# A change to a kernel

A Trainium2 kernel in raw Bass. Each change is traced through the code before it is run; then its result is given, and at the end why.

## The inputs

From the reference program:

~~~python
kernel_name = 'mk_adj_resnorm_d2_adj_r2_8f942a'
_drawn_inputs = setup_inputs
def setup_inputs(seed: int=0):
    np.random.seed(seed)
    _w = jnp.asarray
    def _rec_inputs():
        import jax
        import jax.numpy as jnp
        _gk = jax.random.key(seed)
        x = -0.000929 + 1 * jax.random.normal(jax.random.fold_in(_gk, 1), (8192, 128), jnp.float32)
        _a = jax.random.bernoulli(jax.random.fold_in(_gk, 2), 0.000244141, (8192, 8192))
        _a = jnp.logical_or(_a, jnp.swapaxes(_a, -1, -2))
        _a = jnp.logical_or(_a, jnp.eye(8192, dtype=bool))
        _af = _a.astype(jnp.float32)
        adj = _af
        return (x, adj)
    x, adj = _rec_inputs()
    def _L0_gnn_setup():
        import jax, jax.numpy as jnp
        import numpy as np
        N = 4096
        F_IN = 128
        H = 2
        DH = 64
        NEG = -1000000000.0
        key = jax.random.key(seed)
        k1, k2, k3, k4, k5 = jax.random.split(key, 5)
        node_features = jax.random.normal(k1, (N, F_IN), dtype=jnp.float32)
        adj = (jax.random.uniform(k2, (N, N)) < 32.0 / N).astype(jnp.float32)
        adj = jnp.maximum(adj, jnp.eye(N, dtype=jnp.float32))
        W = jax.random.normal(k3, (H, F_IN, DH), dtype=jnp.float32) * 0.1
        a_self = jax.random.normal(k4, (H, DH), dtype=jnp.float32) * 0.1
        a_neigh = jax.random.normal(k5, (H, DH), dtype=jnp.float32) * 0.1
        bias = jnp.zeros((H * DH,), dtype=jnp.float32)
        return {'node_features': node_features, 'adj_matrix': adj, 'W': W, 'a_self': a_self, 'a_neigh': a_neigh, 'bias': bias}
    _L0_gnn_all = _L0_gnn_setup()
    _L0_gnn_in = {k: v for k, v in _L0_gnn_all.items() if k in ('W', 'a_self', 'a_neigh', 'bias')}
    del _L0_gnn_all
    def _L1_gnn_setup():
        import jax, jax.numpy as jnp
        import numpy as np
        N, D = (4096, 128)
        EDGE_PROB = 0.005
        COS_EPS = 1e-08
        key = jax.random.key(seed)
        kx, ka = jax.random.split(key)
        x = jax.random.normal(kx, (N, D), dtype=jnp.float32)
        adj = (jax.random.uniform(ka, (N, N)) < EDGE_PROB).astype(jnp.float32)
        return {'t': jnp.float32(0.0), 'x': x, 'adj': adj, 'alpha': jnp.float32(0.5), 'beta': jnp.float32(1.0)}
    _L1_gnn_all = _L1_gnn_setup()
    _L1_gnn_in = {k: v for k, v in _L1_gnn_all.items() if k in ('t', 'alpha', 'beta')}
    del _L1_gnn_all
    return {'x': x, 'adj': adj, 'L0_gnn_W': _L0_gnn_in['W'], 'L0_gnn_a_self': _L0_gnn_in['a_self'], 'L0_gnn_a_neigh': _L0_gnn_in['a_neigh'], 'L0_gnn_bias': _L0_gnn_in['bias'], 'L1_gnn_t': _L1_gnn_in['t'], 'L1_gnn_alpha': _L1_gnn_in['alpha'], 'L1_gnn_beta': _L1_gnn_in['beta']}
def setup_inputs(seed=0):
    import zlib
    import numpy as np
    out = dict(_drawn_inputs(seed))
    spreads = {'L0_gnn_bias': (0.0, 0.1)}
    factors = {}
    for name, (base, spread) in spreads.items():
        noise = np.random.default_rng([zlib.crc32(name.encode()), seed]).standard_normal(out[name].shape)
        drawn = base * np.exp(spread * noise) if base else spread * noise
        out[name] = jnp.asarray(drawn.astype(out[name].dtype))
    for name, factor in factors.items():
        out[name] = (out[name] * factor).astype(out[name].dtype)
    return out
~~~

## The kernel

This version passes the check below. Parts that the changes do not touch are left out, as marked.

~~~python
from contextlib import ExitStack
import concourse.bass as bass
from concourse import mybir
from concourse.alu_op_type import AluOpType as ALU
ACT = mybir.ActivationFunctionType
F32 = mybir.dt.float32
F16 = mybir.dt.float16
I32 = mybir.dt.int32
U32 = mybir.dt.uint32
BF16 = mybir.dt.bfloat16
AX_X = mybir.AxisListType.X
RMAX = bass.bass_isa.ReduceOp.max
P = 128
LN_EPS = 1e-5
NORM_FLOOR = 1e-8
SPLIT = 4096.0
def graph_layers_kernel(nc, x, adj, W, a_self, a_neigh, bias, t_in, alpha, beta, out):
    N, D = x.shape
    H, _, DH = W.shape
    NT = N // P
    GB = 4
    GW = GB * P
    NG = N // GW
    CJ = 4
    RING = 4
    CYC = CJ * RING
    TURNS = NT // CYC
    WC = D + H
    VC = 3 * WC + 1
    XC = 2 * D + 2
    DC = 2 * D
    AC = DC + D + 1
    AHEAD = 3
    SB = 4
    NE = 4
    NH = 4
    QT = 4
    NQ = NT // QT
    BITS = 16
    WPT = P // BITS
    NW = NT * WPT
    LEVELS = 3
    SLOTS = 16
    SELF = SLOTS
    ROW = D + 2
    STEPS = (8, 10, 12, SLOTS)
    NGB = 2 * QT
    DQ = 4
    NDQ = 4
    LINKS0 = 52
    LINKS1 = 12
    LINKS_A, LINKS_B = 17, 8
    assert NW <= 512 and NGB * (NT // NGB) == NT
    assert D == P and H * DH == D and NG * GW == N and TURNS * CYC == NT and NG % 2 == 0
    adj_chunks = adj.rearrange("(c t p) (g w) -> g c p t w", t=CJ, p=P, w=GW)
    scratch = nc.dram_tensor("scratch_rows", (N, ROW), F32, kind="Internal").ap()
# ... lines 57 to 59 left out
    with ExitStack() as ctx:
        def sb(name, shape, dt):
            return ctx.enter_context(nc.sbuf_tensor(name, shape, dt))
        def sem(name):
            return ctx.enter_context(nc.semaphore(name))
        psum = ctx.enter_context(nc.psum_tensor("psum", [P, 8, 512], F32))
# ... lines 66 to 69 left out
        TABLE = NT * (VC + 1) // 2
        arena = sb("arena", [P, TABLE + N], F32)
        V = arena[:, 0:TABLE].bitcast(BF16).rearrange("p (t c) -> p t c", c=VC + 1)
# ... lines 73 to 75 left out
        LISTS = NGB * SLOTS * ROW
        rows = arena[:, 0:LISTS].rearrange("p (b s c) -> p b s c", b=NGB, s=SLOTS)
        at = [LISTS]
        def carve(n, dt=F32):
            at[0] += n
            assert LISTS >= TABLE and at[0] <= TABLE + N
            piece = arena[:, at[0] - n:at[0]]
            return piece if dt == F32 else piece.bitcast(dt)
# ... lines 84 to 93 left out
        G = wide[:].rearrange("p (t c) -> p t c", c=WC)
        xsplit = wide[:].bitcast(F16)[:, 0:NT * XC].rearrange("p (t c) -> p t c", c=XC)
        PROD = SLOTS * D
        prod = [wide[:, i * PROD:(i + 1) * PROD].rearrange("p (s d) -> p s d", d=D) for i in range(2)]
        DIAG = DQ * P
# ... lines 99 to 101 left out
        SL = QT * (SLOTS + 1)
# ... lines 103 to 130 left out
        counts = sb("counts", [P, NT + 1], F32)
        most = sb("most", [P, NT + 1], F32)
        steps = sb("steps", [P, NT + 1], I32)
        due = sb("due", [P, NT], F32)
        due_i = sb("due_i", [P, NT], I32)
        degree = sb("degree", [P, NT], F32)
        node_q = sb("node_q", [P, GB], F32)
        sm = sb("sm", [P, 40], F32)
        shorts = sm[:, 38:39]
        smax, negmax = sm[:, 0:H], sm[:, 2:2 + H]
        alpha_t, beta_t = sm[:, 4:5], sm[:, 5:6]
        neg_beta, neg_abs, c0 = sm[:, 6:7], sm[:, 7:8], sm[:, 8:9]
        beta_scale, sig, neg_sig, n_c0, sig_s = sm[:, 9:10], sm[:, 10:11], sm[:, 11:12], sm[:, 12:13], sm[:, 13:14]
        mean, ss, var, rstd, nn = (sm[:, 16 + 4 * i:20 + 4 * i] for i in range(5))
        gmax = sm[:, 36:36 + H]
        dx_f = (ta, tb)
        unit_f = (tc[:], u[:, :, 0:D])
        rden = sb("rden", [P, GB, H], F32)
        mhalf = sb("mhalf", [P, GB], F32)
        x_in = [sem(f"x_in{k}") for k in range(4)]
        w_in = sem("w_in")
        a_in = sem("a_in")
        bias_in = sem("bias_in")
        ab_in = sem("ab_in")
        chunk_in = [sem(f"chunk_in{s}") for s in range(RING)]
        chunk_free = sem("chunk_free")
        consts = sem("consts")
        ids_ready = sem("ids_ready")
        wx_ready = sem("wx_ready")
        xT_ps = sem("xT_ps")
        xT_sb = sem("xT_sb")
        h_ps = sem("h_ps")
        h_sb = sem("h_sb")
        smax_ready = sem("smax_ready")
        gmax_ready = sem("gmax_ready")
        negmax_ready = sem("negmax_ready")
        e_ready = sem("e_ready")
        eh_ready = sem("eh_ready")
        part_hi = sem("part_hi")
        rest1 = sem("rest1")
        part_mid = sem("part_mid")
        table_ready = sem("table_ready")
        scal_ready = sem("scal_ready")
        scal_exp = sem("scal_exp")
        sums_ready = sem("sums_ready")
        sums_free = sem("sums_free")
        elu_in = sem("elu_in")
        elu_exp = sem("elu_exp")
        var_ready = sem("var_ready")
        rstd_ready = sem("rstd_ready")
        norm_in = sem("norm_in")
        norm_pow = sem("norm_pow")
        x1_ready = sem("x1_ready")
        words_ready = sem("words_ready")
        words_free = sem("words_free")
        words_sb = sem("words_sb")
        words_used = sem("words_used")
        rows_ready = sem("rows_ready")
        rows_stored = sem("rows_stored")
        x1_hi = sem("x1_hi")
        x1_lo = sem("x1_lo")
        all_norms = sem("all_norms")
        unit_f32 = sem("unit_f32")
        unit_ps = sem("unit_ps")
        unit_hi_ready = sem("unit_hi_ready")
        unit_ready = sem("unit_ready")
        dx_f32 = sem("dx_f32")
        dx_hi_ready = sem("dx_hi_ready")
        dx_ready = sem("dx_ready")
        total_ps = sem("total_ps")
        total_read = sem("total_read")
        score_ps = sem("score_ps")
        score_exp = sem("score_exp")
        edge_ready = sem("edge_ready")
        hi_ready = sem("hi_ready")
        lo_ready = sem("lo_ready")
        split_free = sem("split_free")
        acc_ready = sem("acc_ready")
        diff_summed = sem("diff_summed")
        u_free = sem("u_free")
        att_copied = sem("att_copied")
        out_ready = sem("out_ready")
        stored = sem("stored")
        row_free = sem("row_free")
        dis_ready = sem("dis_ready")
        dve_chain = sem("dve_chain")
        dve_chain1 = sem("dve_chain1")
        wait_carrier = sem("wait_carrier")
        counted = sem("counted")
        counts_max = sem("counts_max")
        chosen = sem("chosen")
        gather_start = sem("gather_start")
        gathered = [sem(f"gathered{i}") for i in range(NGB)]
        index_ready = sem("index_ready")
        index_used = sem("index_used")
        cos_ready = sem("cos_ready")
        cos_exp = sem("cos_exp")
        coef_ready = sem("coef_ready")
        diag_ready = sem("diag_ready")
        diag_used = sem("diag_used")
        tile_done = sem("tile_done")
        total32_ps = sem("total32_ps")
        total32_read = sem("total32_read")
        near_read = sem("near_read")
        g_var = sem("g_var")
        g_rstd = sem("g_rstd")
        g_out = sem("g_out")
        g_stored = sem("g_stored")
        g_out_free = sem("g_out_free")
        acc = psum[:, 0:GB, :]
        block = ctx.enter_context(nc.Block())
        @block.sync
        def _(sp):
            sp.dma_start(Wx[:, 0:D].rearrange("p (h d) -> p h d", h=H),
                         W.rearrange("h f d -> f h d")).then_inc(w_in, 16)
            sp.dma_start(a_bc[:], a_neigh.rearrange("h d -> (h d)").partition_broadcast(P)).then_inc(a_in, 16)
            sp.dma_start(alpha_t, alpha.rearrange("a b -> (a b)").partition_broadcast(P)).then_inc(ab_in, 16)
            sp.dma_start(beta_t, beta.rearrange("a b -> (a b)").partition_broadcast(P)).then_inc(ab_in, 16)
            for k in range(4):
                sp.dma_start(nodes[:, k * (NT // 4):(k + 1) * (NT // 4), 0:D], x_quarters[k]).then_inc(x_in[k], 16)
            sp.wait_ge(wx_ready, 1)
            sp.dma_start(bias_bc[:], bias.partition_broadcast(P)).then_inc(bias_in, 16)
            def load_chunks(layer):
                with sp.Fori(0, NG) as g:
                    with sp.Fori(0, TURNS) as turn:
                        for s in range(RING):
                            sp.wait_ge(chunk_free, layer * NG * TURNS * RING + (g * TURNS + turn) * RING + s + 1)
                            sp.dma_start(ring[:, s], adj_chunks[g, turn * RING + s]).then_inc(chunk_in[s], 16)
            load_chunks(0)
            sp.wait_ge(chosen, 1)
            dense = sp.value_load(steps[0:1, NT:NT + 1], min_val=0, max_val=1)
            with sp.If(dense > 0):
                load_chunks(1)
            with sp.Else():
                with sp.Fori(0, NQ) as q:
                    sp.wait_ge(g_out, q + 1)
                    sp.dma_start(out_groups[q], tb[:]).then_inc(g_stored, 16)
                    sp.wait_ge(g_stored, q * 16 + 16)
                    sp.sem_inc(g_out_free, 1)
            sp.nop()
        @block.gpsimd
        def _(pool):
            pool.memset(mhalf[:], -0.5).then_inc(consts, 1)
            pool.memset(ones16[:], 1.0).then_inc(consts, 1)
            pool.memset(zeros[:], 0.0).then_inc(consts, 1)
            pool.memset(ident[:], 0.0).then_inc(consts, 1)
            pool.wait_ge(consts, 4)
            pool.affine_select(out=ident[:], in_=ident[:], compare_op=ALU.not_equal, fill=1.0, base=0,
                               pattern=[[-1, P]], channel_multiplier=1).then_inc(consts, 1)
            pool.memset(bits[:], 0.0).then_inc(consts, 1)
            for r in range(BITS):
                pool.wait_ge(consts, 6 + r)
                pool.affine_select(out=bits[:], in_=bits[:], compare_op=ALU.not_equal, fill=float(2 ** r), base=-r,
                                   pattern=[[-BITS, WPT]], channel_multiplier=1).then_inc(consts, 1)
            pool.iota(due_i[:], pattern=[[P, NT]], base=1, channel_multiplier=1).then_inc(ids_ready, 1)
            pool.wait_ge(smax_ready, 1)
            pool.partition_all_reduce(gmax, smax, P, RMAX).then_inc(gmax_ready, 1)
            with pool.Fori(0, NG) as g:
                tiles = bass.ds(g * GB, GB)
                pool.wait_ge(var_ready, g + 1)
                pool.tensor_tensor(rstd, var, mhalf[:, 0:GB], ALU.pow).then_inc(rstd_ready, 1)
                pool.tensor_tensor(dis[:, tiles], deg[:, tiles], mhalf[:, 0:GB], ALU.pow).then_inc(dis_ready, 1)
                pool.wait_ge(norm_in, g + 1)
                pool.tensor_tensor(rnorm[:, tiles], norm2[:, tiles], mhalf[:, 0:GB], ALU.pow).then_inc(norm_pow, 1)
            pool.wait_ge(counted, 1)
            pool.partition_all_reduce(most[:], counts[:], P, RMAX).then_inc(counts_max, 1)
            pool.wait_ge(chosen, 1)
            dense = pool.value_load(steps[0:1, NT:NT + 1], min_val=0, max_val=1)
            with pool.If(dense > 0):
                with pool.Fori(0, NQ // 2) as q2:
                    for b in range(2):
                        tiles = bass.ds((q2 * 2 + b) * QT, QT)
                        pool.wait_ge(unit_ps, q2 * 2 + 1)
                        pool.tensor_tensor(unit_f[b], nodes[:, tiles, 0:D],
                                           rnorm[:, tiles].unsqueeze(2).broadcast_to([P, QT, D]),
                                           ALU.mult).then_inc(unit_f32, 1)
                with pool.Fori(0, NG) as g:
                    pool.wait_ge(var_ready, g + NG + 1)
                    pool.tensor_tensor(rstd, var, mhalf[:, 0:GB], ALU.pow).then_inc(rstd_ready, 1)
                    pool.wait_ge(out_ready, g + 1)
                    pool.dma_start(out_groups[g], tb[:]).then_inc(stored, 16)
                    pool.wait_ge(stored, g * 16 + 16)
                    pool.sem_inc(row_free, 1)
                pool.wait_ge(stored, 16 * NG)
            with pool.Else():
                def gather(q, half):
                    pool.wait_ge(index_ready, q + 1)
                    for b in range(QT):
                        def take(s):
                            c = b * SLOTS + s
                            pool.indirect_dma_start(
                                rows[:, half * QT + b, s, :], None, scratch,
                                bass.IndirectOffsetOnAxis(ap=index_q[:, half, c:c + 1], axis=0),
                                bounds_check=N - 1, oob_is_err=False).then_inc(gathered[half * QT + b], 16)
                        taken = pool.value_load(steps[0:1, bass.ds(q * QT + b, 1)], min_val=STEPS[0], max_val=SLOTS)
                        for s in range(STEPS[0]):
                            take(s)
                        for lo, hi in zip(STEPS, STEPS[1:]):
                            with pool.If(taken > lo):
                                for s in range(lo, hi):
                                    take(s)
                        pool.nop()
                def near_pow(q):
                    pool.wait_ge(g_var, q + 1)
                    pool.tensor_tensor(rstd, var, mhalf[:, 0:GB], ALU.pow).then_inc(g_rstd, 1)
                pool.wait_ge(rows_stored, 16 * NG)
                pool.wait_ge(gather_start, 1)
                gather(0, 0)
                gather(1, 1)
                with pool.Fori(0, NQ // 2 - 1) as q2:
                    for half in range(2):
                        pool.wait_ge(diag_used, (q2 * 2 + half + 1) * QT * SLOTS // DQ + NDQ)
                        gather(q2 * 2 + half + 2, half)
                        near_pow(q2 * 2 + half)
                near_pow(NQ - 2)
                near_pow(NQ - 1)
            pool.nop()
        @block.scalar
        def _(act):
            with act.Fori(0, NQ // 2) as q2:
                act.wait_ge(h_ps, q2 * 2 + 1)
                for b in range(2):
                    act.wait_ge(xT_ps, q2 * 2 + b + 1)
                    act.activation(xT[:, b, :], psum[:, b, :], ACT.Copy).then_inc(xT_sb, 1)
            act.wait_ge(scal_ready, 1)
            act.activation(c0, neg_abs, ACT.Exp).then_inc(scal_exp, 1)
            act.activation(sig, alpha_t, ACT.Exp, scale=-1.0).then_inc(scal_exp, 1)
            act.wait_ge(negmax_ready, 1)
            for h in range(H):
                act.activation(G[:, :, D + h], G[:, :, D + h], ACT.Exp, bias=negmax[:, h:h + 1]).then_inc(e_ready, 1)
            for k in range(TURNS):
                tiles = slice(k * CYC, (k + 1) * CYC)
                act.wait_ge(eh_ready, k + 1)
                act.activation(V[:, tiles, 0:WC], G[:, tiles, :], ACT.Copy).then_inc(part_hi, 1)
                act.wait_ge(rest1, k + 1)
                act.activation(V[:, tiles, WC:2 * WC], G[:, tiles, :], ACT.Copy).then_inc(part_mid, 1)
            with act.Fori(0, NG) as g:
                tiles = bass.ds(g * GB, GB)
                act.wait_ge(sums_ready, g + 1)
                act.wait_ge(words_used, g + 1)
                for b in range(GB):
                    act.activation(words[:, b, 0:NW], psum[:, GB + b, 0:NW], ACT.Copy).then_inc(words_free, 1)
                act.wait_ge(elu_in, g + 1)
                act.activation(tb[:], tb[:], ACT.Exp).then_inc(elu_exp, 1)
                act.wait_ge(rows_ready, g + 1)
                act.dma_start(scratch_groups[g], nodes[:, tiles, :]).then_inc(rows_stored, 16)
            act.wait_ge(chosen, 1)
            dense = act.value_load(steps[0:1, NT:NT + 1], min_val=0, max_val=1)
            def exp_scores(bank, n):
                act.wait_ge(score_ps, n + 1)
                act.activation(psum[:, GB + bank, :], psum[:, GB + bank, :], ACT.Exp, bias=neg_abs,
                               scale=beta_scale).then_inc(score_exp, 1)
            with act.If(dense > 0):
                with act.Fori(0, NQ) as q:
                    tiles = bass.ds(q * QT, QT)
                    act.activation(xsplit[:, tiles, 0:D], nodes[:, tiles, 0:D], ACT.Copy,
                                   scale=SPLIT).then_inc(x1_hi, 1)
                with act.Fori(0, NQ // 2) as q2:
                    for b in range(2):
                        q = q2 * 2 + b
                        act.wait_ge(dx_f32, q + 1)
                        act.activation(dx[:, bass.ds(q * QT, QT), 0:D], dx_f[b][:], ACT.Copy,
                                       scale=SPLIT).then_inc(dx_hi_ready, 1)
                        act.wait_ge(unit_ps, q + 2)
                        act.activation(unit_hi[:, bass.ds(q * QT * P, QT * P)], psum[:, GB + b, :], ACT.Copy,
                                       scale=SPLIT).then_inc(unit_hi_ready, 1)
                exp_scores(0, 0)
                with act.Fori(0, NG) as g:
                    with act.Fori(0, TURNS) as turn:
                        base = act.snap((g * TURNS + turn) * CYC)
                        for k in range(CYC):
                            exp_scores((k + 1) % SB, base + k + 1)
                            act.wait_ge(edge_ready, base + k + 2)
                            act.wait_ge(split_free, base + k + 1)
                            act.activation(edge_hi[:, k % NH, :], edge[:, k % NE, :], ACT.Copy).then_inc(hi_ready, 1)
                    act.wait_ge(diff_summed, g + 2)
                    act.wait_ge(u_free, g + 1)
                    act.activation(u[:, :, 0:D + 1], acc[:, :, DC:AC], ACT.Copy).then_inc(att_copied, 1)
            with act.Else():
                def near_weights(q, half):
                    act.wait_ge(cos_ready, q + 1)
                    act.activation(weight, cosine, ACT.Exp, bias=neg_abs, scale=beta_t).then_inc(cos_exp, 1)
                    act.wait_ge(coef_ready, q + 1)
                    for d in range(QT * SLOTS // DQ):
                        act.wait_ge(diag_used, q * (QT * SLOTS // DQ) + d + 1)
                        b, s = divmod(d * DQ, SLOTS)
                        for k in range(DQ):
                            last = act.activation(diag[d % NDQ][:, k, :], ident[:], ACT.Copy,
                                                  scale=coef[half][:, b, s + k:s + k + 1])
                        last.then_inc(diag_ready, 1)
                with act.Fori(0, NQ // 2) as q2:
                    for half in range(2):
                        near_weights(q2 * 2 + half, half)
            act.nop()
        @block.tensor
        def _(pe):
            pe.sem_inc(chunk_free, RING)
            pe.sem_inc(sums_free, GB)
            pe.sem_inc(words_free, GB)
            pe.sem_inc(diag_used, NDQ)
            pe.sem_inc(near_read, 2)
            pe.sem_inc(split_free, NH)
            for start in (h_ps, unit_ps, unit_ready, dx_ready, diff_summed, att_copied, edge_ready, lo_ready, row_free,
                          words_used, g_out_free):
                pe.sem_inc(start, 1)
            pe.wait_ge(consts, 6 + BITS)
            pe.wait_ge(wx_ready, 1)
            for q2 in range(NQ // 2):
                pe.wait_ge(x_in[q2 // 2], 16)
                for b in range(2):
                    for t in range(QT):
                        last = nc.tensor.transpose(psum[:, b, t * P:(t + 1) * P], nodes[:, (q2 * 2 + b) * QT + t, 0:D],
                                                   ident[:])
                    last.then_inc(xT_ps, 1)
                if q2:
                    pe.wait_ge(h_sb, q2 * 2)
                for b in range(2):
                    pe.wait_ge(xT_sb, q2 * 2 + b + 1)
                    for t in range(QT):
                        c = (t % 2) * 256
                        last = nc.tensor.matmul(psum[:, 2 + 2 * b + t // 2, c:c + WC],
                                                xT[:, b, t * P:(t + 1) * P], Wx[:], start=True, stop=True)
                    last.then_inc(h_ps, 1)
            pe.wait_ge(h_sb, NQ)
            def sweep(bank, cols, first):
                return nc.tensor.matmul(psum[:, bank, 0:cols], zeros[:, 0:P], zeros[:, 0:cols],
                                        start=first, stop=not first, skip_group_check=True)
            def neighbour_sums(g, turn, first):
                pe.wait_ge(table_ready, turn + 1)
                for s in range(RING):
                    pe.wait_ge(chunk_in[s], (g * TURNS + turn + 1) * 16)
                    for b in range(GB):
                        if first and s == 0:
                            pe.wait_ge(sums_free, g * GB + b + 1)
                            pe.wait_ge(words_free, g * GB + b + 1)
                        for t in range(CJ):
                            adj_ji = ring_bf[:, s, t, b * P:(b + 1) * P, 1]
                            nc.tensor.matmul(psum[:, b, 0:VC], adj_ji, V[:, turn * CYC + s * CJ + t, 0:VC],
                                             start=first and s == 0 and t == 0, stop=False, skip_group_check=True)
                            last = nc.tensor.matmul(psum[:, GB + b, bass.ds((turn * CYC + s * CJ + t) * WPT, WPT)],
                                                    adj_ji, bits[:], start=True, stop=True, skip_group_check=True)
                    last.then_inc(chunk_free, 1)
            with pe.Fori(0, NG) as g:
                neighbour_sums(g, 0, True)
                with pe.Fori(1, TURNS) as turn:
                    neighbour_sums(g, turn, False)
                for b in range(GB):
                    last = sweep(b, VC, False)
                last.then_inc(sums_ready, 1)
            pe.wait_ge(chosen, 1)
            dense = pe.value_load(steps[0:1, NT:NT + 1], min_val=0, max_val=1)
            with pe.If(dense > 0):
                pe.wait_ge(x1_lo, NG)
                pe.wait_ge(sums_free, NG * GB + GB)
                sweep(0, D, True)
                with pe.Fori(0, NQ) as q:
                    for t in range(QT):
                        for part in (0, D + 1):
                            nc.tensor.matmul(psum[:, 0, 0:D], ones16[:], xsplit[:, q * QT + t, part:part + D],
                                             start=False, stop=False, skip_group_check=True)
                sweep(0, D, False).then_inc(total_ps, 1)
                with pe.Fori(0, NQ // 2) as q2:
                    pe.wait_ge(unit_ready, q2 * 2 + 1)
                    for b in range(2):
                        pe.wait_ge(unit_f32, q2 * 2 + b + 1)
                        for t in range(QT):
                            last = nc.tensor.transpose(psum[:, GB + b, t * P:(t + 1) * P], unit_f[b][:, t, :], ident[:])
                        last.then_inc(unit_ps, 1)
                pe.wait_ge(unit_ready, NQ + 1)
                pe.wait_ge(dx_ready, NQ + 1)
                pe.wait_ge(total_read, 1)
                def scores(bank, tile, group):
                    hi_j, lo_j = (part[:, bass.ds(tile * P, P)] for part in (unit_hi, unit_lo))
                    hi_i, lo_i = (part[:, bass.ds(group * GW, GW)] for part in (unit_hi, unit_lo))
                    nc.tensor.matmul(psum[:, GB + bank, :], hi_j, hi_i, start=True, stop=False)
                    nc.tensor.matmul(psum[:, GB + bank, :], hi_j, lo_i, start=False, stop=False)
                    nc.tensor.matmul(psum[:, GB + bank, :], lo_j, hi_i, start=False, stop=True).then_inc(score_ps, 1)
                for n in range(AHEAD):
                    scores(n, n, 0)
                with pe.Fori(0, NG) as g:
                    pe.wait_ge(diff_summed, g + 1)
                    pe.wait_ge(att_copied, g + 1)
                    for b in range(GB):
                        sweep(b, AC, True)
                    with pe.Fori(0, TURNS) as turn:
                        base = pe.snap((g * TURNS + turn) * CYC)
                        next_turn = pe.snap((turn + 1) % TURNS)
                        next_group = pe.snap((g + (turn + 1) // TURNS) % NG)
                        for s in range(RING):
                            pe.wait_ge(chunk_in[s], (g * TURNS + turn + NG * TURNS + 1) * 16)
                            for t in range(CJ):
                                k = s * CJ + t
# ... lines 523 to 570 left out
        def _(dve):
            v = nc.vector
            class Chain:
                def __init__(self, sem):
                    self.sem, self.base, self.n = sem, 0, 0
                def start(self, base):
                    self.base, self.n = base, 0
                def __call__(self, ins, settle=False):
                    self.n += 1
                    ins.then_inc(self.sem, 1)
                    dve.wait_ge(self.sem, self.base + self.n)
                    if settle:
                        settled()
            def settled():
                dve.sem_inc(wait_carrier, 1)
            link = Chain(dve_chain)
            def per_tile(ap):
                return ap.unsqueeze(2).broadcast_to([P, GB, D])
            def all_tiles(ap):
                return ap.unsqueeze(1).broadcast_to([P, GB, D])
# ... lines 591 to 613 left out
            def times_e(k):
                tiles = slice(k * CYC, (k + 1) * CYC)
                h_view = G[:, tiles, 0:D].rearrange("p t (h d) -> p t h d", h=H)
                v.tensor_tensor(h_view, h_view, G[:, tiles, D:WC].unsqueeze(3).broadcast_to([P, CYC, H, DH]),
                                ALU.mult).then_inc(eh_ready, 1)
# ... lines 619 to 634 left out
            FIRST = link.n
            def centre(y, link, done):
                link(v.tensor_reduce(mean, y, AX_X, ALU.add))
                link(v.tensor_scalar(mean, mean, -1.0 / D, None, ALU.mult))
                link(v.tensor_tensor(ta[:], y, per_tile(mean), ALU.add))
                link(v.tensor_tensor(tb[:], ta[:], ta[:], ALU.mult))
                link(v.tensor_reduce(ss, tb[:], AX_X, ALU.add))
                v.tensor_scalar(var, ss, 1.0 / D, LN_EPS, ALU.mult, ALU.add).then_inc(done, 1)
# ... lines 643 to 710 left out
            def counts_deg(tiles):
                return degree[:, tiles]
            def dense_layer():
# ... lines 714 to 722 left out
                    for b in range(2):
                        q = q2 * 2 + b
                        tiles = bass.ds(q * QT, QT)
                        v.tensor_tensor(dx_f[b][:], nodes[:, tiles, 0:D],
                                        dis[:, tiles].unsqueeze(2).broadcast_to([P, QT, D]), ALU.mult).then_inc(dx_f32, 1)
                    for b in range(2):
                        q = q2 * 2 + b
                        tiles = bass.ds(q * QT, QT)
                        cols = bass.ds(q * QT * P, QT * P)
                        dve.wait_ge(dx_hi_ready, q + 1)
                        v.scalar_tensor_tensor(out=dx[:, tiles, D:DC], in0=dx_f[b][:], scalar=SPLIT, in1=dx[:, tiles, 0:D],
                                               op0=ALU.mult, op1=ALU.subtract).then_inc(dx_ready, 1)
                        dve.wait_ge(unit_hi_ready, q + 1)
                        v.scalar_tensor_tensor(out=unit_lo[:, cols], in0=psum[:, GB + b, :], scalar=SPLIT,
                                               in1=unit_hi[:, cols], op0=ALU.mult,
                                               op1=ALU.subtract).then_inc(unit_ready, 1)
                dve.wait_ge(total_ps, 1)
                v.tensor_scalar(total_bc[:], psum[:, 0, 0:D], c0, None, ALU.mult).then_inc(total_read, 1)
                dve.wait_ge(total_read, 1)
                dve.wait_ge(unit_ready, NQ + 1)
                dve.sem_inc(u_free, 1)
                link1 = Chain(dve_chain1)
                with dve.Fori(0, NG) as g:
                    with dve.Fori(0, TURNS) as turn:
                        base = dve.snap((g * TURNS + turn) * CYC)
                        def masked(k):
                            if k % CJ == 0:
                                dve.wait_ge(chunk_in[k // CJ], (g * TURNS + turn + NG * TURNS + 1) * 16)
                            if k == 0 or k >= NE:
                                dve.wait_ge(lo_ready, base + max(k - NE + 1, 0) + 1)
                            dve.wait_ge(score_exp, base + k + 1)
                            v.scalar_tensor_tensor(out=edge[:, k % NE, :], in0=psum[:, GB + k % SB, :], scalar=c0,
                                                   in1=ring[:, k // CJ, k % CJ, :], op0=ALU.subtract,
                                                   op1=ALU.mult).then_inc(edge_ready, 1)
                        masked(0)
                        for k in range(CYC):
                            if k + 1 < CYC:
                                masked(k + 1)
                            dve.wait_ge(hi_ready, base + k + 1)
                            v.tensor_tensor(edge_lo[:, k % NH, :], edge[:, k % NE, :], edge_hi[:, k % NH, :],
                                            ALU.subtract).then_inc(lo_ready, 1)
                    link1.start(dve.snap(g * LINKS1))
                    tiles = bass.ds(g * GB, GB)
                    dve.wait_ge(acc_ready, g + 1)
                    v.tensor_reduce(ta[:], acc[:, :, 0:DC].rearrange("p b (k c) -> p b c k", k=2), AX_X,
                                    ALU.add).then_inc(diff_summed, 1)
                    dve.wait_ge(att_copied, g + 2)
                    link1(v.tensor_scalar(nn, u[:, :, D], n_c0, None, ALU.add))
                    link1(v.reciprocal(nn, nn))
                    v.tensor_scalar(mean, dis[:, tiles], 1.0 / SPLIT, None, ALU.mult)
                    link1(v.tensor_scalar(nn, nn, sig_s, None, ALU.mult))
                    dve.wait_ge(row_free, g + 1)
                    v.tensor_tensor(tb[:], u[:, :, 0:D], all_tiles(total_bc[:]), ALU.add).then_inc(u_free, 1)
                    dve.wait_ge(u_free, g + 2)
                    link1(v.tensor_tensor(tb[:], tb[:], per_tile(nn), ALU.mult))
                    dve.wait_ge(diff_summed, g + 2)
                    link1(v.tensor_tensor(ta[:], ta[:], per_tile(mean), ALU.mult))
                    link1(v.tensor_tensor(ta[:], ta[:], tb[:], ALU.add))
                    link1(v.scalar_tensor_tensor(out=tc[:], in0=nodes[:, tiles, 0:D], scalar=neg_sig, in1=ta[:],
                                                op0=ALU.mult, op1=ALU.add))
                    centre(tc[:], link1, var_ready)
                    dve.wait_ge(rstd_ready, g + NG + 1)
                    v.tensor_tensor(tb[:], ta[:], per_tile(rstd), ALU.mult).then_inc(out_ready, 1)
                    assert link1.n == LINKS1, link1.n
            def gathered_layer():
                v.memset(rows[:, :, STEPS[0]:, :], 0.0)
                v.memset(ones32, 1.0).then_inc(gather_start, 1)
                near = Chain(dve_chain1)
                def next_index(q, half):
                    v.tensor_copy(index_q[:, half, :].rearrange("p (b s) -> p b s", s=SLOTS),
                                  index[:, bass.ds(q * QT, QT), :]).then_inc(index_ready, 1)
                def coefficients(q, half, base):
                    near.start(base)
                    tiles = bass.ds(q * QT, QT)
                    bufs = slice(half * QT, (half + 1) * QT)
                    c17 = coef[half]
                    for b in range(QT):
                        reach = dve.value_load(due_i[0:1, bass.ds(q * QT + b, 1)], min_val=16 * STEPS[0],
                                               max_val=16 * SLOTS * NT // NGB)
                        dve.wait_ge(gathered[half * QT + b], reach)
                        near(v.tensor_tensor(prod[b % 2], rows[:, half * QT + b, :, 0:D],
                                             nodes[:, q * QT + b, 0:D].unsqueeze(1).broadcast_to([P, SLOTS, D]),
                                             ALU.mult))
                        ins = v.tensor_reduce(cosine[:, b, 0:SLOTS], prod[b % 2], AX_X, ALU.add)
                    near(ins)
                    near(v.tensor_tensor(cosine[:, :, 0:SLOTS], cosine[:, :, 0:SLOTS], rows[:, bufs, :, D], ALU.mult))
                    near(v.tensor_tensor(cosine[:, :, SELF], norm2[:, tiles], rnorm[:, tiles], ALU.mult))
                    v.tensor_tensor(cosine, cosine, per_slot(rnorm[:, tiles]), ALU.mult).then_inc(cos_ready, 1)
                    near(v.tensor_tensor(hop[:, :, 0:SLOTS], rows[:, bufs, :, D + 1], is_slot[:, tiles, 0:SLOTS],
                                         ALU.mult))
                    near(v.tensor_scalar(hop[:, :, SELF], dis[:, tiles], 1.0, None, ALU.mult))
                    near(v.tensor_tensor(hop, hop, per_slot(dis[:, tiles]), ALU.mult))
                    dve.wait_ge(cos_exp, q + 1)
                    near(v.scalar_tensor_tensor(out=weight, in0=weight, scalar=c0, in1=is_slot[:, tiles, :],
                                                op0=ALU.subtract, op1=ALU.mult))
                    share = quotient[:, half, :]
                    near(v.tensor_reduce(share, weight, AX_X, ALU.add))
                    near(v.tensor_scalar(share, share, n_c0, None, ALU.add))
                    near(v.reciprocal(share, share))
                    near(v.tensor_scalar(share, share, sig, None, ALU.mult))
                    near(v.tensor_tensor(weight, weight, per_slot(share), ALU.mult))
                    near(v.tensor_tensor(c17, weight, hop, ALU.add))
                    v.tensor_scalar(c17[:, :, SELF], c17[:, :, SELF], sig, None, ALU.subtract).then_inc(coef_ready, 1)
                    assert near.n == LINKS_A, near.n
                def finish(q, half, base):
                    near.start(base)
                    tiles = bass.ds(q * QT, QT)
                    dve.wait_ge(g_out_free, q + 1)
                    near(v.tensor_tensor(ta[:], nodes[:, tiles, 0:D], per_tile(coef[half][:, :, SELF]), ALU.mult))
                    near(v.tensor_tensor(tb[:], all_tiles(total_bc[:]), per_tile(quotient[:, half, :]), ALU.mult))
                    near(v.tensor_tensor(ta[:], ta[:], tb[:], ALU.add))
                    dve.wait_ge(diag_used, q * (QT * SLOTS // DQ) + QT * SLOTS // DQ + NDQ)
                    v.tensor_tensor(tc[:], ta[:], psum[:, half * QT:(half + 1) * QT, 0:D], ALU.add)\
                     .then_inc(near_read, 1)
                    dve.wait_ge(near_read, q + 3)
                    centre(tc[:], near, g_var)
                    dve.wait_ge(g_rstd, q + 1)
                    v.tensor_tensor(tb[:], ta[:], per_tile(rstd), ALU.mult).then_inc(g_out, 1)
                    assert near.n == LINKS_B, near.n
                def per_slot(ap):
                    return ap.unsqueeze(2).broadcast_to([P, QT, SLOTS + 1])
                next_index(0, 0)
                next_index(1, 1)
                dve.wait_ge(total32_ps, 1)
                v.tensor_scalar(total_bc[:], psum[:, 7, 0:D], c0, None, ALU.mult).then_inc(total32_read, 1)
                dve.wait_ge(total32_read, 1)
                LINKS_AB = LINKS_A + LINKS_B
                coefficients(0, 0, 0)
                next_index(2, 0)
                with dve.Fori(0, NQ // 2 - 1) as q2:
                    for half in range(2):
                        q = q2 * 2 + half
                        base = dve.snap(q * LINKS_AB + LINKS_A)
                        coefficients(q + 1, 1 - half, base)
                        next_index((q + 3) % NQ, 1 - half)
                        finish(q, half, base + LINKS_A)
                base = (NQ - 2) * LINKS_AB + LINKS_A
                coefficients(NQ - 1, 1, base)
                finish(NQ - 2, 0, base + LINKS_A)
                finish(NQ - 1, 1, base + LINKS_AB)
            dve.wait_ge(bias_in, 16)
            v.memset(is_slot[:, :, SELF], 1.0)
            with dve.Fori(0, NG) as g:
                tiles = bass.ds(g * GB, GB)
                link.start(dve.snap(g * LINKS0 + FIRST))
                quotient_and_norm(g, tiles)
                v.tensor_copy(node_q[:], node_id[:, tiles])
                dve.wait_ge(norm_pow, g + 1)
                dve.wait_ge(dis_ready, g + 1)
                v.tensor_scalar(rnorm[:, tiles], rnorm[:, tiles], 1.0 / NORM_FLOOR, None,
                                ALU.min).then_inc(rows_ready, 1)
                list_neighbours(g, tiles)
                assert link.n == LINKS0, link.n
            link.start(NG * LINKS0 + FIRST)
            link(v.scalar_tensor_tensor(out=due[:], in0=counts[:, 0:NT], scalar=1.0, in1=degree[:], op0=ALU.add,
                                        op1=ALU.not_equal))
            v.tensor_reduce(counts[:, NT:NT + 1], due[:], AX_X, ALU.max).then_inc(counted, 1)
            dve.wait_ge(counts_max, 1)
            slots, flag = most[:, 0:NT], steps[:, NT:NT + 1]
            link(v.tensor_scalar(due[:], slots, float(STEPS[0]), float(STEPS[1] - STEPS[0]), ALU.is_gt, ALU.mult))
            link(v.tensor_scalar(due[:], due[:], float(STEPS[0]), None, ALU.add))
            for lo, hi, more in zip(STEPS[1:], STEPS[2:], (counts, degree)):
                link(v.tensor_scalar(more[:, 0:NT], slots, float(lo), float(hi - lo), ALU.is_gt, ALU.mult))
                link(v.tensor_tensor(due[:], due[:], more[:, 0:NT], ALU.add))
            v.tensor_copy(steps[:, 0:NT], due[:])
            v.tensor_copy(flag, most[:, NT:NT + 1])
            link(v.tensor_scalar(due[:], due[:], 16.0, None, ALU.mult))
            for t in range(NGB, NT, NGB):
                link(v.tensor_tensor(due[:, t:t + NGB], due[:, t:t + NGB], due[:, t - NGB:t], ALU.add))
            v.tensor_copy(due_i[:], due[:]).then_inc(chosen, 1)
            dve.wait_ge(chosen, 1)
            dense = dve.value_load(steps[0:1, NT:NT + 1], min_val=0, max_val=1)
            with dve.If(dense > 0):
                dense_layer()
            with dve.Else():
                gathered_layer()
            dve.nop()
_INS = ['x', 'adj', 'L0_gnn_W', 'L0_gnn_a_self', 'L0_gnn_a_neigh', 'L0_gnn_bias', 'L1_gnn_t', 'L1_gnn_alpha',
        'L1_gnn_beta']
def kernel(**inputs):
    import numpy as _np
    import concourse.bacc as _bacc
    from concourse import mybir as _mybir
    from concourse.bass_utils import run_bass_kernel_spmd as _run
    nc = _bacc.Bacc("TRN2", target_bir_lowering=False, num_devices=1)
    arrays, args = {}, []
    for name in _INS:
        a = _np.ascontiguousarray(inputs[name])
        if a.size == 1:
            a = a.reshape(1, 1)
        arrays[f"in_{name}_dram"] = a
        args.append(nc.dram_tensor(f"in_{name}_dram", a.shape, _mybir.dt.from_np(a.dtype), kind="ExternalInput").ap())
    out = nc.dram_tensor("out_0_dram", inputs["x"].shape, F32, kind="ExternalOutput").ap()
    graph_layers_kernel(nc, *args, out)
    r = _run(nc, [arrays], core_ids=[0])
    return r.results[0]["out_0_dram"]
~~~

## The check

Each version is built for the chip and then run in the instruction-level simulator with its race detector on. The run must end, and the outputs must be finite and agree with the reference within bounds. A version can fail by a data race, a semaphore race, a deadlock, NaN or inf, wrong values, a read of memory that it has not written, or a refusal by the build. The simulator fills memory that was never written with NaN and refuses most reads of bytes that still belong to an earlier tile. The race detector takes semaphore waits and drains, with what follows from them, as order. Queue order serves between TensorE's matmuls and transposes, except in the row-tile case below; on another engine it does not order a compute instruction's write after an earlier compute instruction's read, whatever the distance. It also counts as data races, when nothing orders them, two engines on one PSUM bank and 32-partition quadrant, reads included; two matmuls from different row tiles of one tiling mode into one bank and quadrant; and two Pool instructions in which different Q7 cores both read or both write the same 16 partitions, the cores being counted from each operand's start partition. A wait on an engine's compute instruction covers its earlier compute instructions. Most reads of SBUF or PSUM bytes last written under another tensor's name are refused, padding included.

## Change 1, to the kernel above

~~~diff
--- before.py
+++ after.py
@@ -885,7 +885,7 @@
                 link(v.tensor_scalar(more[:, 0:NT], slots, float(lo), float(hi - lo), ALU.is_gt, ALU.mult))
                 link(v.tensor_tensor(due[:], due[:], more[:, 0:NT], ALU.add))
             v.tensor_copy(steps[:, 0:NT], due[:])
-            v.tensor_copy(flag, most[:, NT:NT + 1])
+            v.memset(flag, 1)
             link(v.tensor_scalar(due[:], due[:], 16.0, None, ALU.mult))
             for t in range(NGB, NT, NGB):
                 link(v.tensor_tensor(due[:, t:t + NGB], due[:, t:t + NGB], due[:, t - NGB:t], ALU.add))
~~~

### Trace

1. The diff has one hunk. `v.tensor_copy(flag, most[:, NT:NT + 1])` becomes `v.memset(flag, 1)`. It touches `flag = steps[:, NT:NT + 1]` (int32, SBUF, [128,1]) and drops the only read of `most[:, NT]` in the printed lines. No semaphore is added or removed.

2. Legality: a VectorE memset to SBUF, 4-byte dtype, aligned. The constant is 1 for an I32 view, which is small and exact in fp32. `value_load(... max_val=1)` admits it, and `dense > 0` holds.

3. Is the flag visible before use? After the memset comes chained work on `due`, ending in `v.tensor_copy(due_i[:], due[:]).then_inc(chosen, 1)`. SP, Pool, ACT, PE and DVE all run `wait_ge(chosen, 1)` before `value_load`. A wait on that instruction covers earlier DVE ones, and `steps[:, 0:NT]` is disjoint from column NT. The order is closed. All engines read 1, so none takes a different branch.

4. Consequence: `counts[:, NT]` (did any node exceed the slot list) no longer decides. With this sparse graph the passing kernel may have chosen the gathered branch, so the dense branch may be new code for the run. It needs its own trace. Sizes: N=8192, NT=64, NG=16, CYC=16, TURNS=4, NQ=16.

5. Setup counts. `unit_ps` starts at 1. Pool waits 1, writes `unit_f[0]`, `unit_f[1]`; PE waits `unit_f32` 1 and 2; `unit_ps` becomes 2, 3; ACT waits q+2 = 2, 3. Pool's next trip waits 3. Last: q=15 gives `unit_ps` 17, as ACT asks. `unit_ready` and `dx_ready` start at 1 and gain 16 to reach 17, which PE awaits as NQ+1. No deadlock here.

6. Do ACT and DVE meet on banks 4 and 5? ACT reads `psum[:, GB + b, :]` and increments `unit_hi_ready`; DVE waits q+1 before reading. PE rewrites after `unit_ready` q2*2+1 (3 at q2=1), which includes both DVE reads. Closed.

7. Bank 0: PE waits `sums_free` 16*4+4 = 68, which starts at 4 and would need 64 from the first layer. The total is read by DVE, and `total_read` gates PE before the group sweeps. Closed as far as printed.

8. Main loop. ACT runs `exp_scores(0, 0)`, then at g=0, k=0 waits `score_ps` 2, `edge_ready` 2 (start 1 plus `masked(0)`), `split_free` 1 (start 4). Last trip: base=1008, k=15 waits `score_ps` 1025; PE's wrapped indices `next_group ... % NG` and AHEAD=3 indicate scores beyond 1024, though the inner lines are left out. DVE waits `lo_ready` 1 at k=0 (start 1), and 2 at k=4, given after k=0's `edge_lo`. No cycle.

9. Group end. `diff_summed` starts at 1; after g=0 it is 2, ACT waits 2 and `u_free` 1 (from `dve.sem_inc(u_free, 1)`), copies, and `att_copied` becomes 2, as DVE waits. PE at g=1 waits both at 2, so it overwrites banks 0–3 after both reads. Middle g=8 waits 9 and 9. ACT and DVE read the banks in turn.

10. Could `ta` be rewritten under an earlier DVE read? The read in `v.tensor_tensor(tb[:], ta[:], per_tile(rstd), ...)` precedes a whole group whose `hi_ready` waits follow ACT's waits on later DVE `edge_ready` increments; that orders the read before the next reduce. `tb` versus the output DMA: `row_free` starts at 1 and g=1 needs 2, given after `stored` 16. Closed. The chain: 7 own links plus 5 in `centre` equals `LINKS1` = 12.

11. Chunks: layer 1 waits `chunk_in[s]` at (g*4+turn+64+1)*16, starting at 1040, after layer 0's 1024; SP issues `load_chunks(1)` under the same flag. The dense `chunk_free` increment lies in left-out lines.

12. Shared memory: `arena` and `wide` are reused by `dx`, `unit_hi`, `xsplit`. ACT and DVE write after `chosen`, reached by DVE after consuming every first-layer sum; earlier PE reads of `V` are therefore finished. The `rows_stored` DMAs only read `nodes`, which printed dense lines do not write.

13. Values: both branches compute the same layer. Dense sums all edges with an fp16 hi/lo split scaled by 4096; if rows are layer-normalised over 128 entries, |x| stays below about 11.4, or 46,700, under fp16's 65504. `sig_s` and `1.0 / SPLIT` take the scale out again. The dense branch is the general one, so no neighbour is lost.

14. Left-out parts of `dense_layer`, `list_neighbours` and `quotient_and_norm` are not guessed at. The riskiest new access is each engine's load of the memset flag, closed by `wait_ge(chosen, 1)`. The forecast is a slower but correct run through the dense branch; the residual risk is in the unseen lines.

Verdict before the run: it passes the check (chance of passing: 83 in 100).

### Result

The version failed with a semaphore race.

~~~text
SemaphoreRace: The program ends on core 0 but no engine of the core is ordered after these semaphore increments. Wait for each on core 0 before the program ends (a plain Pool drain also waits for Pool's own DMAs):
  semaphore $145 rows_stored: Activation (I-1723) (incremented it to 16), Activation (I-1723) (incremented it to 32), Activation (I-1723) (incremented it to 48), 12 more, and last Activation (I-1723) (incremented it to 256)
~~~

## Trying a fix

The message says that none of the 16 increments of `rows_stored` (three listed, 12 more, the last to 256) is ordered before the program's end. They come from ScalarE's `act.dma_start(scratch_groups[g], nodes[:, tiles, :]).then_inc(rows_stored, 16)`, once per group, NG = 8192 / 512 = 16. The only printed wait, `pool.wait_ge(rows_stored, 16 * NG)`, stands in Pool's `Else`. `v.memset(flag, 1)` sends every engine down `dense > 0`, so that wait never runs, while the stores are issued before the branch. `chosen` is a VectorE increment and says nothing of their completion. A repair can supply a wait for 256 on the dense path too. Pool's dense branch already ends with the like wait on `stored`; beside it, the gathered branch stays untouched.

~~~diff
--- before.py
+++ after.py
@@ -313,4 +313,5 @@
                     pool.sem_inc(row_free, 1)
                 pool.wait_ge(stored, 16 * NG)
+                pool.wait_ge(rows_stored, 16 * NG)
             with pool.Else():
                 def gather(q, half):
~~~

Pool now reaches its end only after `rows_stored` is 256, which orders all 16 stores before the program ends. The count is reached before ScalarE even enters its branch, apart from DMA completion, and depends on nothing Pool does later, so no cycle arises. The flag stays forced to 1. The message names no other semaphore; what remains is a wrong value or race in the left-out dense lines that the end check did not show, a small risk. Chance of passing: 91 in 100.

The patched version passed the check.

The pass confirms that the missing completion wait was the fault, and that the dense branch has no other one that this check finds; the patched version was not run on a chip. The patch cures the fault: Pool ends only after the row stores have landed. The forced flag stays, and the wait, Pool's last in the dense branch, adds no order inside the dense layer. The end of ScalarE's dense branch would serve too.

## Why change 1 failed

The rule comes from the message: some engine of the core has to be ordered after every DMA's semaphore increment before the program ends. It holds even for a store whose data nobody reads later.

Before the change, Pool's wait in `Else` met it. As the unchanged kernel passed with the same dense branch, which lacked the wait, its flag copied from `most` must have selected `Else`.

Harm on a chip is unclear. The printed dense lines never read `scratch`, so no printed use makes the output depend on these stores. The Trainium skill's page "DMA: Bandwidth & Descriptors" says that only the full count shows that the data has landed.

The trace in hindsight. Step 12 met the right semaphore and dropped it: "The `rows_stored` DMAs only read `nodes`". That leaves out their write to `scratch_groups[g]`. The step asked whether the source was overwritten, not who waits for the completion.

Step 3 established that every engine takes the dense branch, and step 4 said that the branch needed its own trace, but no step listed the waits lost with `Else`. Step 10 used the dense side's `stored` only to protect `tb`. The closing `pool.wait_ge(stored, 16 * NG)`, which the patched version now pairs with the missing wait, was a printed cue that DMAs are waited for before the end.

Step 14 ranked the flag load as the riskiest access, although step 3 had closed it. It also placed the residual risk in the unseen lines, while the increment and the skipped wait are both printed. Steps 5, 8 and 10 recount correctly, but they tested progress and buffer reuse within dense work, not completion of work started before it.

To carry over. When a change forces one side of a runtime branch, list the waits on the skipped side and match them to DMA increments issued before the branch. A DMA whose only wait is on the skipped side can be left unwaited at the program's end (a plain Pool drain waits only for Pool's own DMAs), even if nothing on the taken side reads its data.
